# A change to a kernel

A Trainium2 kernel in raw Bass. Each change is traced through the code before it is run; then its result is given, and at the end why.

## The inputs

From the reference program:

~~~python
kernel_name = 'mk_sandwich_d1_jaxref_r8_e312d3'
~~~

The reference program's inputs, by name, type and shape:

~~~text
L0_attn_x: float32 [16, 256, 128]
L0_attn_W_qkv: float32 [128, 384]
L0_attn_b_qkv: float32 [384]
L0_attn_W_out: float32 [128, 128]
L0_attn_b_out: float32 [128]
L0_ffn_Wfc_s: float32 [128, 512]
L0_ffn_bfc_s: float32 [512]
L0_ffn_Wproj_s: float32 [512, 128]
L0_ffn_bproj_s: float32 [128]
L0_ffn_Wr: float32 [128, 8]
L0_ffn_Wfc: float32 [8, 128, 512]
L0_ffn_bfc: float32 [8, 512]
L0_ffn_Wproj: float32 [8, 512, 128]
L0_ffn_bproj: float32 [8, 128]
~~~

## The kernel

This version passes the check below. Parts that the changes do not touch are left out, as marked.

~~~python
import struct
from contextlib import ExitStack
import concourse.bass as bass
from concourse import mybir
ALU = mybir.AluOpType
ACT = mybir.ActivationFunctionType
F32 = mybir.dt.float32
BF16 = mybir.dt.bfloat16
F32R = mybir.dt.float32r
I32 = mybir.dt.int32
U32 = mybir.dt.uint32
AX_X = mybir.AxisListType.X
P = 128
D = 128
H, E = 16, 8
L = 256
TILES = 4
STEP = TILES * P
# ... lines 19 to 33 left out
def sandwich_kernel(nc, x, w_qkv, b_qkv, w_out, b_out, wfc_s, bfc_s, wproj_s, bproj_s, wr, wfc, bfc, wproj,
# ... lines 35 to 38 left out
    NS = TOKENS // STEP
# ... lines 40 to 59 left out
    with ExitStack() as ctx:
# ... lines 61 to 69 left out
        before = sb("before", [P, P], BF16)
# ... lines 71 to 85 left out
        def early(*shape):
# ... lines 87 to 89 left out
            part = shared[:, taken[0]:taken[0] + size]
            taken[0] += size
            if len(shape) == 2:
                return part.rearrange("p (a b) -> p a b", a=shape[0])
            if len(shape) == 3:
                return part.rearrange("p (a b c) -> p a b c", a=shape[0], b=shape[1])
            return part
# ... lines 97 to 142 left out
        KV = sb("KV", [P, E, STEP])
# ... lines 144 to 148 left out
        qn = early(STEP)
        Z = sb("Z", [P, E, STEP])
        attn = early(TILES, D)
        rows_of_step = [sb(f"rows{n}", [P, 2, TILES, ROW]) for n in range(2)]
        xn2 = sb("xn2", [P, TILES, D])
# ... lines 154 to 189 left out
        kvz = [w[:].rearrange("p a t -> p (a t)") for w in (KV, Z)]
# ... lines 191 to 209 left out
        bK = bV[0]
# ... lines 211 to 227 left out
        names = """waited x_first x_second w_first w_rest bias_in rows_in b2_in bias_parts packed_w packed_b
            consts setup_pe setup_dve setup_act ln0_late k_copied k_eps
            ln0_mv ln0_st ve0_ready pow0_done ln0_rstd xn_first kv_last xn_ready t0_done xnt_ready q_mm k_mm v_mm q_read k_read v_ready qk_ready
            kv_prod kc_ready kv_sum p_ready den_done den_inv rden_ready exp_done qn_ready z0_ready z_ready z1_ready out_done
# ... lines 232 to 251 left out
        def over_blocks(eng, step, extra=0, first=1):
            def one(b, n, t):
                step(b, n, lambda k: t - (k > n))
            for b in range(first * NBUF):
                one(b, b % NBUF, b // NBUF)
            with eng.Fori(first, NB // NBUF) as t:
# ... lines 258 to 279 left out
        def from_on(b, first):
            return not isinstance(b, int) or b >= first
        def store(sp, g, done, count):
            sp.wait_ge(s[done], count)
# ... lines 284 to 286 left out
        def _(sp):
# ... lines 288 to 295 left out
            for k, src in enumerate((b_out, bproj_s)):
                sp.dma_start(bias_raw[0:96:32, k],
                             src.rearrange("(o d) -> o d", o=1).broadcast_to([3, D])).then_inc(s["rows_in"], 16)
# ... lines 299 to 314 left out
            sp.dma_start(b12[:, :, CH:CH + D], bproj.rearrange("(o e) d -> o e d", o=1).broadcast_to([P, NE, D])
# ... lines 316 to 341 left out
                sp.wait_ge(s["scattered"], 16 * 2 * TILES * COUNTED)
                sp.wait_ge(s["scattered_late"], 16 * 2 * TILES * (NS - COUNTED))
                sp.wait_ge(s["table_ready"], 2)
            def load_weights(b, n):
                who = sp.value_load(table[0:1, bass.ds(b, 1)], min_val=0, max_val=NE - 1)
                if from_on(b, NBUF):
                    sp.wait_ge(s["blk_yr"], b - NBUF + 1)
                    alone(sp)
                if isinstance(b, int) and b == NBUF // 2:
                    sp.wait_ge(s["out_done"], NS)
                sp.dma_start(wb[n], packed[bass.ds(who, 1), :, :].rearrange("e p n -> p (e n)")
                             ).then_inc(wb_in[n], 16)
            def load_block(b, n, turn):
                if isinstance(b, int) and b == CLOSES_AT:
                    lists_closed()
                if isinstance(b, int) and b == 0:
                    load_weights(0, 0)
                    load_weights(1, 1)
                    sp.wait_ge(s["scattered"], 16 * 2 * TILES * COUNTED)
                elif not isinstance(b, int) or b > 1:
                    load_weights(b, n)
                at = sp.value_load(table[0:1, bass.ds(b + NB, 1)], min_val=0,
                                   max_val=NE * LIST + (SPARE - 1) * BLK)
                sp.dma_start(xb[n][:], lists[bass.ds(at, BLK), :].rearrange("(c p) n -> p c n", p=P)
                             ).then_inc(xb_in[n], 16)
                if isinstance(b, int) and CLOSED - NE < b <= CLOSED:
                    close_list(b - 1 - CLOSED + NE)
            over_blocks(sp, load_block, first=3)
            for n in range(NBUF):
                sp.wait_ge(blk_scat[n], 32 * ((NB - n + NBUF - 1) // NBUF))
            for n, (j, k) in enumerate(PIECES):
                g, a, b = j // TILES, j % TILES, j % TILES + k
# ... lines 374 to 386 left out
        def _(pool):
# ... lines 388 to 411 left out
            def root0(a, b, count):
                g.tensor_tensor(rstd0[:, a:b], ve0[:, a:b], neg_half[:, 0:b - a], ALU.pow
                                ).then_inc(s["pow0_done"], 1)
                pool.wait_ge(s["pow0_done"], count)
                g.tensor_tensor(shift0[:, a:b], neg_mean0[:, a:b], rstd0[:, a:b], ALU.mult
                                ).then_inc(s["ln0_rstd"], 1)
            def inv_std0_early():
                a, b = TILES, 4 * TILES
                pool.wait_ge(s["ln0_mv"], 4)
                g.tensor_scalar(ve0[:, a:b], mv0[:, a:b, 1], 1.0, LN_EPS, ALU.mult, ALU.add)
                g.tensor_scalar(neg_mean0[:, a:b], mv0[:, a:b, 0], -1.0, None, ALU.mult)
                g.tensor_scalar(neg_sum0[:, 0:b], mv0[:, 0:b, 0], -float(D), None, ALU.mult
# ... lines 424 to 426 left out
            def means_late():
                a = NT // 2
                pool.wait_ge(s["ln0_late"], 1)
                g.tensor_scalar(neg_mean0[:, a:], sum0[:], -1.0 / D, None, ALU.mult)
                g.tensor_scalar(neg_sum0[:, a:], sum0[:], -1.0, None, ALU.mult).then_inc(s["ln0_late"], 1)
            def inv_std0_late():
                a = NT // 2
                pool.wait_ge(s["ln0_late"], 3)
                g.tensor_scalar(ve0[:, a:], sq0[:], 1.0 / D, LN_EPS, ALU.mult, ALU.add).then_inc(s["ve0_ready"], 1)
# ... lines 436 to 442 left out
            def inv_std2(count):
                pool.wait_ge(s["sq_done"], count)
                alone(pool)
                g.tensor_scalar(ve[:, 2], sq2[:], 1.0 / D ** 3, LN_EPS, ALU.mult, ALU.add)
                g.tensor_scalar(neg_mean[:, 2], neg_sum2[:], 1.0 / D, None, ALU.mult).then_inc(s["ve2_ready"], 1)
                pool.wait_ge(s["ve2_ready"], count)
                g.tensor_tensor(rstd[:, 2], ve[:, 2], neg_half[:, 0:TILES], ALU.pow).then_inc(s["pow2_done"], 1)
                pool.wait_ge(s["pow2_done"], count)
                g.tensor_tensor(shift[:, 2], neg_mean[:, 2], rstd[:, 2], ALU.mult).then_inc(s["ln2_rstd"], 1)
            def inv_std(which, count):
                pool.wait_ge(s[f"ln{which}_mv"], count)
                g.tensor_tensor(ve[:, which], mv[:, which, :, 1], ln_eps[:], ALU.add)
                g.tensor_tensor(neg_mean[:, which], mv[:, which, :, 0], minus_one[:], ALU.mult
                                ).then_inc(s[f"ve{which}_ready"], 1)
                pool.wait_ge(s[f"ve{which}_ready"], count)
                g.tensor_tensor(rstd[:, which], ve[:, which], neg_half[:, 0:TILES], ALU.pow
                                ).then_inc(s[f"pow{which}_done"], 1)
                pool.wait_ge(s[f"pow{which}_done"], count)
                g.tensor_tensor(shift[:, which], neg_mean[:, which], rstd[:, which], ALU.mult
# ... lines 462 to 497 left out
            def scatters(i, first, last):
                if first == 0:
# ... lines 500 to 502 left out
                pos, rows = pos_of_step[second_set(i)], rows_of_step[second_set(i)]
                landed = s["scattered_late"] if isinstance(i, int) and i - 2 >= COUNTED else s["scattered"]
                for m in range(first, last):
                    g.indirect_dma_start(
                        out=lists, out_offset=bass.IndirectOffsetOnAxis(ap=pos[:, m:m + 1], axis=0),
                        in_=rows[:, m // TILES, m % TILES, :], in_offset=None).then_inc(landed, 16)
            def route_gaps(i):
# ... lines 510 to 512 left out
            def route_chosen(i):
# ... lines 514 to 517 left out
            def last_pairs(i):
# ... lines 519 to 521 left out
                for pair in range(3 if from_on(i, FREE) else 2, 4):
                    pool.wait_ge(vr_in[pair], 64 * (i + 1))
                    g.tensor_tensor(KV[:, 2 * pair:2 * pair + 2], keys.unsqueeze(1).broadcast_to([P, 2, STEP]),
                                    vr[:, 2 * pair:2 * pair + 2], ALU.mult).then_inc(s["kv_last"], 1)
# ... lines 526 to 529 left out
            def route_placed(i):
                pool.wait_ge(s["place_ready"], i - 1)
                if from_on(i, 3):
                    pool.wait_ge(s["pos_ready"], i - 2)
                g.tensor_tensor(placed[:], onehot[:], place[:].unsqueeze(1).broadcast_to([P, 2, TILES, NE]),
                                ALU.mult).then_inc(s["placed_ready"], 1)
                g.tensor_tensor(chosen_acc[:], chosen_acc[:], chosen[:], ALU.add
                                ).then_inc(s["acc_ready"], 1)
            def iteration(i, head, tail, nxt, routed):
                if isinstance(i, int) and i == 1:
                    last_pairs(1)
                if tail:
                    inv_std(1, i)
                if isinstance(i, int) and i == 0:
                    inv_std0_early()
                if nxt and routed:
                    route_gaps(i)
                if isinstance(i, int) and i == 0:
                    means_late()
                if head and not (isinstance(i, int) and i == 1):
                    last_pairs(i)
                if nxt and routed:
                    route_chosen(i)
                if tail:
                    pool.wait_ge(s["attn_ready"], i)
                    sum_of_x1(i)
                    Xs = X[:, bass.ds(TILES * (i - 1), TILES), :]
# ... lines 557 to 577 stand in the diff
                if routed:
                    scatters(i, 0 if head else 1, 2 * TILES)
            all_iterations(pool, iteration)
            def scatter_block(b, n, turn):
                if isinstance(b, int) and b == 2:
                    scatters(NS + 1, 0, 2 * TILES)
                last = isinstance(b, int) and b >= NB - HALVED
                if last:
                    pool.wait_ge(s["half_yr"], b + 1 - NB + HALVED)
                else:
                    pool.wait_ge(s["blk_yr"], b + 1)
                    alone(pool)
                for c in range(2):
# ... lines 591 to 597 left out
            def residual(g, first, last):
                a, b = TILES * g + first, TILES * g + last
# ... lines 600 to 607 left out
        def _(act):
# ... lines 609 to 615 left out
            a.activation(neg_ident[:], ident[:], ACT.Copy, scale=-1.0)
            def normal(which, dst, src, ready, count, total=None):
                act.wait_ge(s[f"ln{which}_rstd"], count)
# ... lines 619 to 659 left out
            def rows_to_project(st, again):
                act.wait_ge(s["t0_done"], st + 1)
                if again:
                    act.wait_ge(s["v_mm"], st)
                a.activation(xn_t[:], bT[:], ACT.Copy).then_inc(s["xnt_ready"], 1)
            def k_maps(st):
                act.wait_ge(s["k_mm"], st + 1)
                a.activation(r_qk[:, 1], bB[:], ACT.Relu, bias=bk_col)
                act.wait_ge(s["v_ready"], st + 1)
                a.activation(bE[:], bB[:], ACT.Exp, bias=bk_col).then_inc(s["k_read"], 1)
            def q_maps(st):
                act.wait_ge(s["q_mm"], st + 1)
                act.wait_ge(s["qk_ready"], 2 * st)
                a.activation(e_qk[:, 0], bA[:], ACT.Exp, bias=bq_scaled[:], scale=E ** -0.5)
                a.activation(r_qk[:, 0], bA[:], ACT.Relu, bias=bq_scaled[:],
                             scale=E ** -0.5).then_inc(s["q_read"], 1)
# ... lines 676 to 682 stand in the diff
                if again:
                    act.wait_ge(s["kv_prod"], prods(st, 0))
                    act.wait_ge(s["kv_last"], lasts(st))
                a.activation(vr[:, 0], (bV[1] if again else bH)[:], ACT.Identity, bias=bv_col).then_inc(s["v_ready"], 1)
            def first_maps():
                act.wait_ge(s["setup_dve"], 2)
                v_rows(0, False)
                act.wait_ge(s["k_mm"], 1)
                a.activation(e_qk[:, 1], bB[:], ACT.Exp, bias=bk_col).then_inc(s["k_copied"], 1)
                a.activation(r_qk[:, 1], bB[:], ACT.Relu, bias=bk_col).then_inc(s["k_read"], 1)
                act.wait_ge(s["q_mm"], 1)
                a.activation(e_qk[:, 0], bA[:], ACT.Exp, bias=bq_scaled[:], scale=E ** -0.5)
                a.activation(r_qk[:, 0], bA[:], ACT.Relu, bias=bq_scaled[:],
                             scale=E ** -0.5).then_inc(s["q_read"], 1)
            def copy_keys(st):
                act.wait_ge(s["kv_prod"], prods(st, 2))
                a.activation(keys, bK[:], ACT.Copy).then_inc(s["k_copied"], 1)
            def setup_weights():
                act.wait_ge(s["setup_pe"], 3)
                for half, bank in enumerate((bO, bV[1])):
                    ins = a.activation(wout_rot[:, 4 * half:4 * half + 4],
                                       bank[:].rearrange("p (a d) -> p a d", a=4), ACT.Copy)
                ins.then_inc(s["setup_act"], 1)
                act.wait_ge(s["w_rest"], 48)
                a.activation(w1s_hi[:], w1s_sb[:], ACT.Copy).then_inc(s["w1s_hi"], 1)
            act.wait_ge(s["w_first"], 32)
            for m in range(3):
                ins = a.activation(wqkv_sb[:, m], wqkv_raw[:, m * D:(m + 1) * D].rearrange("p (h e) -> p e h", h=H),
                                   ACT.Copy)
            ins.then_inc(s["setup_act"], 1)
            ln0_first()
            rows_to_project(0, False)
            first_maps()
            late_sums()
            copy_keys(0)
            def gelus(st, first, last, banks=(bH,) * CH):
                for c in range(first, last):
                    act.wait_ge(s["fc_done"], CH * st + c + 1)
                    a.activation(hs[:, c], banks[c][:], ACT.Gelu_apprx_tanh,
                                 bias=bias_cols[:, NE * CH + c:NE * CH + c + 1]).then_inc(s["gelu_done"], 1)
            def shared_out(st):
                act.wait_ge(s["sh_done"], st + 1)
                a.activation(SH[:, bass.ds(TILES * st, TILES), :], bA[:].rearrange("p (t d) -> p t d", t=TILES),
                             ACT.Copy).then_inc(s["sh_read"], 1)
            def rows_of(i):
                act.wait_ge(s["xn2_ready"], i - 1)
# ... lines 729 to 736 stand in the diff
                             ).then_inc(s["rows_ready"], 1)
            def rest_of_x(i):
                if from_on(i, 3):
                    act.wait_ge(s["fc_done"], CH * (i - 2))
                act.wait_ge(s["xt2_rest"], i - 1)
                a.activation(xt2_lo[:], bT[:], ACT.Copy).then_inc(s["xt2_lo"], 1)
            def attention_out(i):
                if from_on(i, 2):
                    act.wait_ge(s["sq_done"], i - 1)
                normal(1, lambda j: attn[:, j], lambda j: bO[:, j * D:(j + 1) * D], "attn_ready", i, attn_sum)
            def second_norm(i):
                if from_on(i, 2):
                    act.wait_ge(s["t2_done"], i - 1)
                    act.wait_ge(s["rows_ready"], i - 1)
                normal(2, lambda j: xn2[:, j], lambda j: Xt(i - 1, j), "xn2_ready", i)
            def second_input(i, bank=bT):
                act.wait_ge(s["t2_done"], i)
                a.activation(xt2[:], bank[:], ACT.Copy).then_inc(s["xt2_ready"], 1)
            def iteration(i, head, tail, nxt, routed):
                if not head:
                    rest_of_x(i)
                    rows_of(i)
                    gelus(i - 2, 0, CH, spread_h)
                    return
                if routed:
# ... lines 762 to 779 stand in the diff
                a.activation(rden8[:], rden[:].unsqueeze(2).broadcast_to([P, TILES, E, H]), ACT.Copy
                             ).then_inc(s["rden_ready"], 1)
# ... lines 782 to 791 stand in the diff
                    shared_out(i - 2)
                if nxt:
                    v_rows(i + 1, True)
                    k_maps(i + 1)
                if tail:
                    squares_of_x1(i)
                if nxt:
                    q_maps(i + 1)
                if routed:
                    rows_of(i)
                if isinstance(i, int) and i == 0:
                    late_squares()
                if tail:
# ... lines 805 to 809 left out
                    a.activation(xt2_hi[:], bT[:], ACT.Copy)
                    second_input(i)
            all_iterations(act, iteration)
            def step(b, n, turn):
# ... lines 814 to 816 left out
                if not isinstance(b, int) or b < NB:
# ... lines 818 to 820 left out
                    a.activation(w_hi[n % 2][:], wb[n][:, 0:HID], ACT.Copy).then_inc(s["blk_whi"], 1)
# ... lines 822 to 845 left out
            def shared_in(g):
# ... lines 847 to 850 left out
                a.activation(fin_bank[g][:], SH[:, TILES * g:TILES * (g + 1)].rearrange("p t d -> p (t d)"),
                             ACT.Copy).then_inc(s["fin_sh"], 1)
# ... lines 853 to 870 left out
        def _(pe):
            t = nc.tensor
            def warm_up(n, bank=bH):
                for _ in range(n):
                    t.matmul(bank[:].rearrange("p (t d) -> p t d", t=TILES), zeros[:],
                             zeros[:].unsqueeze(1).broadcast_to([P, TILES, D]), start=True, stop=True)
# ... lines 877 to 887 left out
            warm_up(1, bK)
# ... lines 889 to 893 left out
            def add_bias(bank, which):
                t.matmul(bank[:].rearrange("p (t d) -> p t d", t=TILES), ones3[:],
                         bias3[:, which].unsqueeze(1).broadcast_to([P, TILES, D]), start=True, stop=False,
# ... lines 897 to 937 left out
            def fc(st, c, again, bank):
                if bank is pair_h[c] and c >= 2:
                    pe.wait_ge(s["gelu_done"], CH * st + c - 1)
                elif again:
                    pe.wait_ge(s["gelu_done"], CH * st)
                hi, lo = [part[:, c * P:(c + 1) * P] for part in (w1s_hi, w1s_lo)]
# ... lines 944 to 946 left out
            def proj(st, c):
                pe.wait_ge(s["gelu_done"], CH * st + c + 1)
                for j in range(TILES):
                    ins = t.matmul(bA[:, j * D:(j + 1) * D], hs[:, c, j * P:(j + 1) * P], w2s_sb[:, c],
                                   start=False, stop=True, skip_group_check=True)
                if c == CH - 1:
                    ins.then_inc(s["sh_done"], 1)
            def k_plus_eps(st):
                pe.wait_ge(s["k_read"], st + 1)
                t.matmul(bE[:], ones3[:], feat3[:].broadcast_to([P, STEP]), start=False, stop=True,
                         skip_group_check=True).then_inc(s["k_eps"], 1)
            def proj_bias(st):
                if isinstance(st, int) and st + 2 < NS or not isinstance(st, int):
                    pe.wait_ge(s["q_read"], st + 3)
                if from_on(st, 1):
                    pe.wait_ge(s["sh_read"], st)
                add_bias(bA, 1)
            def out_part(st, part):
# ... lines 965 to 973 stand in the diff
                        ins = t.matmul(bO[:, j * D:(j + 1) * D], Z[:, d, j * P:(j + 1) * P], wout_rot[:, d],
                                       start=False, stop=True, skip_group_check=True)
                if part == 4:
                    ins.then_inc(s["out_done"], 1)
            def logits(i):
                if isinstance(i, int) and i == NS:
                    pe.wait_ge(s["kv_sum"], 4 * NS)
                elif isinstance(i, int) and i > NS:
                    pe.wait_ge(s["acc_ready"], i - 2)
                else:
                    pe.wait_ge(s["k_read"], i + 1)
                for j in range(TILES):
                    ins = t.matmul(ps_lg(i)[:, j * NE:(j + 1) * NE], xt2[:, j * P:(j + 1) * P], wr_sb[:],
                                   start=True, stop=True)
                ins.then_inc(s["lg_done"], 1)
            def ranks(i):
# ... lines 990 to 993 left out
                for j in range(TILES - 1):
                    n = TILES - 1 - j
                    t.matmul(rk[:, j + 1:, :], ones_bf[:],
                             chosen[:, j, :].unsqueeze(1).broadcast_to([P, n, NE]), start=False, stop=False,
                             skip_group_check=True)
                for j in range(TILES):
                    ins = t.matmul(rk, ones_bf[:], chosen_acc[:, j, :].unsqueeze(1).broadcast_to([P, TILES, NE]),
# ... lines 1001 to 1006 left out
            def iteration(i, head, tail, nxt, routed):
# ... lines 1008 to 1011 left out
                if not head:
# ... lines 1013 to 1024 left out
                    for c in range(CH):
                        proj(i - 2, c)
                    return
                if routed:
# ... lines 1029 to 1037 left out
                if head:
                    pe.wait_ge(s["k_read"], i + 1)
                    pe.wait_ge(s["p_ready"], i + 1)
                    if routed:
                        pe.wait_ge(s["lg_read"], i - 1)
                    t.matmul(ps_den, ones3[:], eps3[:].broadcast_to([P, TILES * H]), start=True, stop=False,
                             skip_group_check=True)
                    for j in range(TILES):
                        ins = t.matmul(ps_den[:, j * H:(j + 1) * H], pden[:, j * P:(j + 1) * P], head_ones[:],
                                       start=False, stop=True, skip_group_check=True)
                    ins.then_inc(s["den_done"], 1)
                if routed:
                    fc(i - 2, 2, ga, pair_h[2])
                    fc(i - 2, 3, ga, pair_h[3])
                if not again:
                    warm_up(9)
                if nxt:
                    ln0_transposes(i + 1)
                if isinstance(i, int) and i == 1:
# ... lines 1057 to 1063 stand in the diff
                        ins = t.transpose(bB[:, j * P:(j + 1) * P],
# ... lines 1065 to 1070 stand in the diff
                if nxt:
                    project(i + 1)
                if again:
                    pe.wait_ge(s["attn_ready"], i)
                else:
                    pe.wait_ge(s["setup_act"], 2)
                add_bias(bO, 0)
                if isinstance(i, int) and i == 1:
                    warm_up(12)
                if not nxt:
                    pe.wait_ge(s["gelu_done"], CH * (NS - 2))
                    warm_up(6, bV[1])
                    pe.wait_ge(s["acc_ready"], COUNTED)
# ... lines 1084 to 1089 left out
                if not nxt:
                    warm_up(8, bV[1])
                out_part(i, 1)
                if nxt:
# ... lines 1094 to 1096 left out
                if tail:
                    if nxt:
                        pe.wait_ge(s["xnt_ready"], i + 2)
                    pe.wait_ge(s["xn2_ready"], i)
                    transposes(xn2, "t2_done")
                out_part(i, 4)
                if tail:
# ... lines 1104 to 1121 left out
            def first_layer(b, n, turn):
# ... lines 1123 to 1130 left out
                for c in range(CH):
                    w = [part[m % 2][:, c * P:(c + 1) * P] for part in (w_hi, w_lo)]
# ... lines 1133 to 1162 left out
            def step(b, n, turn):
                at = b if isinstance(b, int) else -1
                if at == 2:
# ... lines 1166 to 1170 left out
                    transposes(xn2, "t2_done", bS)
# ... lines 1172 to 1187 left out
            def cleared(g):
                t.matmul(fin_bank[g][:].rearrange("p (t d) -> p t d", t=TILES), zeros[:],
                         zeros[:].unsqueeze(1).broadcast_to([P, TILES, D]), start=True, stop=False,
# ... lines 1191 to 1212 left out
            for c in range(CH):
                proj(NS - 1, c)
# ... lines 1215 to 1220 left out
        def _(dve):
# ... lines 1222 to 1226 left out
            def mean_var(which, count):
                dve.wait_ge(s[f"ln{which}_st"], count)
# ... lines 1229 to 1246 left out
            v.tensor_scalar(neg_mean0[:, 0:TILES], mv0[:, 0:TILES, 0], -1.0, None, ALU.mult
# ... lines 1248 to 1256 left out
            v.tensor_scalar(bq_scaled[:], bS[:, 64:65], E ** -0.5, None, ALU.mult).then_inc(s["setup_dve"], 1)
# ... lines 1258 to 1263 left out
            dve.wait_ge(s["x_second"], 16)
            ln0_sums(1)
            dve.wait_ge(x_in[0], 16)
            ln0_sums(2)
            ln0_sums(3)
            for st in range(1, 4):
                ln0_mean_var(st)
            links = [0]
            def link(ins):
                links[0] += 1
                ins.then_inc(s["tab"], 1)
                dve.wait_ge(s["tab"], links[0])
            link(v.memset(bS[:], PAIR_OF_ONES))
# ... lines 1277 to 1283 stand in the diff
                v.tensor_tensor(KV[:, 2 * pair:2 * pair + 2], bK[:].unsqueeze(1).broadcast_to([P, 2, STEP]),
                                vr[:, 2 * pair:2 * pair + 2], ALU.mult).then_inc(s["kv_prod"], 1)
            def sums(i, part):
                if part == 3 or part == 2 and not from_on(i, FREE):
                    dve.wait_ge(s["kv_last"], lasts(i) + (1 if from_on(i, FREE) else part - 1))
                else:
                    dve.wait_ge(s["kv_prod"], prods(i, part + 1))
                w = KV[:, 2 * part:2 * part + 2].rearrange("p a t -> p (a t)")
# ... lines 1292 to 1303 stand in the diff
            def logits_in(i):
                dve.wait_ge(s["lg_done"], i - 1)
                v.tensor_copy(lg[:], ps_lg(i).rearrange("p (t e) -> p t e", t=TILES)).then_inc(s["lg_read"], 1)
            def route_top(i):
                dve.wait_ge(s["lg_read"], i - 1)
                if from_on(i, 3):
                    dve.wait_ge(s["idx_ready"], i - 2)
# ... lines 1311 to 1316 stand in the diff
                    v.max_index(topi[:, j], top[:, j], lg[:, j]).then_inc(s["top_ready"], 1)
            def route_gaps(i):
                g = gap[:, bass.ds(TILES * (i - 2), TILES)]
                v.tensor_tensor(g, top[:, :, 1], top[:, :, 0], ALU.subtract).then_inc(s["idx_ready"], 1)
            def route_hot(i):
                dve.wait_ge(s["top_ready"], 2 * TILES * (i - 1))
                v.tensor_tensor(onehot[:], topi[:, :, 0:2].rearrange("p t k -> p k t").unsqueeze(3)
                                .broadcast_to([P, 2, TILES, NE]),
                                iota8[:].unsqueeze(1).unsqueeze(1).broadcast_to([P, 2, TILES, NE]),
                                ALU.is_equal).then_inc(s["hot_ready"], 1)
            def route_chosen(i):
                dve.wait_ge(s["hot_ready"], i - 1)
                if from_on(i, 3):
                    dve.wait_ge(s["rank_done"], i - 2)
                v.tensor_tensor(chosen[:], onehot[:, 0], onehot[:, 1], ALU.add).then_inc(s["chosen_ready"], 1)
            def route_place(i):
                dve.wait_ge(s["rank_done"], i - 1)
                v.tensor_tensor(place[:], ps_rank(i).rearrange("p (t e) -> p t e", t=TILES),
                                list_base[:].unsqueeze(1).broadcast_to([P, TILES, NE]),
                                ALU.add).then_inc(s["place_ready"], 1)
            def route_placed(i):
                if i <= NS:
                    v.tensor_tensor(chosen_acc[:], chosen_acc[:], chosen[:], ALU.add
                                    ).then_inc(s["acc_ready"], 1)
                dve.wait_ge(s["place_ready"], i - 1)
                v.tensor_tensor(placed[:], onehot[:], place[:].unsqueeze(1).broadcast_to([P, 2, TILES, NE]),
                                ALU.mult).then_inc(s["placed_ready"], 1)
            def route_pos(i):
                dve.wait_ge(s["placed_ready"], i - 1)
                if from_on(i, 3) and not second_set(i):
                    dve.wait_ge(s["scattered"], 16 * 2 * TILES * (min(i - 2, COUNTED) if isinstance(i, int) else i - 2))
                pos = pos_of_step[second_set(i)]
                with nc.allow_low_precision(reason="one term of each sum is a row number, the others are zero"):
# ... lines 1350 to 1356 stand in the diff
                dve.wait_ge(s["cnt_done"], n)
                v.tensor_copy(cnt[:], (bB if n == 1 else bS)[0:1, 0:NE]).then_inc(s["cnt_read"], 1)
            M = LIST // BLK - 1
            def list_blocks(counts, compare):
                link(v.tensor_tensor(full16[:], counts.unsqueeze(2).broadcast_to([1, NE, M]), steps16[:], compare))
                link(v.tensor_reduce(nblk[:], full16[:], AX_X, ALU.add))
            def block_experts(first, last, ends_of):
                k = last - first
                link(v.tensor_tensor(past[:, 0:k], bnum[:, 0:k], ends_of.unsqueeze(1).broadcast_to([1, k, NE]),
                                     ALU.is_ge))
                link(v.tensor_reduce(tabf[:, first:last], past[:, 0:k], AX_X, ALU.add))
                link(v.tensor_scalar(tabf[:, first:last], tabf[:, first:last], float(NE - 1), None, ALU.min))
            def block_rows(first, last):
                k, at = last - first, tabf[:, NB + first:NB + last]
                link(v.tensor_tensor(pastj[:, 0:k], past[:, 0:k], jump[:].unsqueeze(1).broadcast_to([1, k, NE]),
                                     ALU.mult))
# ... lines 1373 to 1375 left out
                v.tensor_copy(table[:, first:last], tabf[:, first:last])
                v.tensor_copy(table[:, NB + first:NB + last], at).then_inc(s["table_ready"], 1)
            def early_table():
# ... lines 1379 to 1381 left out
                link(v.tensor_tensor_scan(cum[:], one8[:], nblk[:], 0.0, ALU.mult, ALU.add))
                link(v.tensor_scalar(cum_done[:, 1:], cum[:], float(EARLY), None, ALU.min))
                v.tensor_scalar(first_row[:], one8[:, 0:1], 0.0, None, ALU.mult)
                link(v.tensor_tensor(done[:, 0:NE], cum_done[:, 1:], cum_done[:, 0:NE], ALU.subtract))
                link(v.tensor_scalar(jump[:], done[:, 0:NE], -float(BLK), float(LIST), ALU.mult, ALU.add))
                block_experts(0, EARLY, cum_done[:, 1:])
                block_rows(0, EARLY)
            def late_table(part):
                if part == 1:
                    list_blocks(cnt[:], ALU.is_gt)
                    link(v.tensor_tensor(nblk[:], nblk[:], done[:, 0:NE], ALU.subtract))
                if part == 2:
                    v.tensor_tensor(step_up[:], done[:, 1:], done[:, 0:NE], ALU.subtract)
                    v.tensor_scalar(first_row[:], done[:, 0:1], float(BLK), None, ALU.mult)
                    link(v.tensor_tensor_scan(cum[:], one8[:], nblk[:], 0.0, ALU.mult, ALU.add))
                    link(v.tensor_tensor(step_up[:], step_up[:], nblk[:], ALU.subtract))
                    link(v.tensor_scalar(jump[:], step_up[:], float(BLK), float(LIST), ALU.mult, ALU.add))
                if part == 3:
                    block_experts(EARLY, NB, cum[:])
                if part == 4:
                    block_rows(EARLY, NB)
            def iteration(i, head, tail, nxt, routed):
                again = from_on(i, 1)
                alone_here = routed and not nxt
                if not head:
# ... lines 1407 to 1411 left out
                if head and not again:
# ... lines 1413 to 1417 left out
                    v.tensor_tensor(bK[:], e_qk[:, 1], r_qk[:, 1], ALU.add).then_inc(s["qk_ready"], 1)
                    dve.wait_ge(s["qk_ready"], 1)
                    v.tensor_tensor_scan(KC[:], keep[:], bK[:], 0.0, ALU.mult, ALU.add).then_inc(s["kc_ready"], 1)
# ... lines 1421 to 1424 left out
                elif head:
# ... lines 1426 to 1430 left out
                    v.scalar_tensor_tensor(out=bK[:], in0=bE[:], scalar=1.0 + FEAT_EPS, in1=r_qk[:, 1],
                                           op0=ALU.min, op1=ALU.add).then_inc(s["qk_ready"], 1)
                    dve.wait_ge(s["qk_ready"], 2 * i + 2)
                    v.tensor_tensor_scan(KC[:], keep[:], bK[:], 0.0, ALU.mult,
                                         ALU.add).then_inc(s["kc_ready"], 1)
                if head:
                    dve.wait_ge(s["kc_ready"], i + 1)
                    if again:
                        dve.wait_ge(s["den_done"], i)
                    v.scalar_tensor_tensor(out=pden[:], in0=q0[:], scalar=FEAT_EPS, in1=KC[:], op0=ALU.add,
                                           op1=ALU.mult).then_inc(s["p_ready"], 1)
                    prod(i, 0)
                    prod(i, 1)
                    sums(i, 0)
                if tail:
                    dve.wait_ge(s["out_done"], i)
# ... lines 1447 to 1456 stand in the diff
                if routed:
                    route_hot(i)
                if alone_here:
                    route_chosen(i)
                if head:
                    dve.wait_ge(s["den_done"], i + 1)
                    if again:
                        dve.wait_ge(s["rden_ready"], i)
                    v.reciprocal(rden[:].rearrange("p t h -> p (t h)"), ps_den).then_inc(s["den_inv"], 1)
                    if from_on(i, FREE):
                        prod(i, 2)
                    sums(i, 1)
                if head:
                    dve.wait_ge(s["exp_done"], i + 1)
                    dve.wait_ge(s["kv_prod"], prods(i + 1, 0))
# ... lines 1472 to 1498 stand in the diff
                if not nxt:
                    early_table()
            dve.wait_ge(s["consts"], 4)
            all_iterations(dve, iteration)
            def list_ends():
                dve.wait_ge(s["cnt_read"], 2)
                link(v.tensor_tensor(tabf[:, 2 * NB:2 * NB + NE], cnt[:], list_base[0:1, :], ALU.add))
                v.tensor_copy(ends[:], tabf[:, 2 * NB:2 * NB + NE]).then_inc(s["ends_ready"], 1)
            DIAG_LAG = 8
            LATE = 5
            def final_gates():
                dve.wait_ge(s["gate_exp"], 1)
                v.tensor_scalar(gates[:, 0], gates[:, 1], 1.0, None, ALU.add).then_inc(s["gate_w"], 1)
# ... lines 1512 to 1514 left out
                v.tensor_tensor(gates[:, 1], gates[:, 1], gates[:, 0], ALU.mult).then_inc(s["gate_w"], 1)
                dve.wait_ge(s["gate_w"], 3)
            def both_gates(n):
# ... lines 1518 to 1522 left out
                v.tensor_tensor(dst, ident[:].unsqueeze(1).broadcast_to([P, 2, P]), w.broadcast_to([P, 2, P]),
                                ALU.mult).then_inc(s["diag_ready"], 1)
            def step(b, n, turn):
                if not isinstance(b, int) or b < NB:
                    dve.wait_ge(s["blk_tp"], b + 1)
                    if from_on(b, 2):
                        dve.wait_ge(s["blk_fc"], b - 1)
                    v.tensor_copy(x_hi[n % 2][:], blk_t[n % 2]).then_inc(s["blk_xhi"], 1)
                    dve.wait_ge(s["blk_whi"], b + 1)
                    v.tensor_tensor(w_lo[n % 2][:], wb[n][:, 0:HID], w_hi[n % 2][:].bitcast(F32), ALU.subtract
                                    ).then_inc(s["blk_wlo"], 1)
                    dve.wait_ge(s["blk_xhi"], b + 1)
# ... lines 1535 to 1541 stand in the diff
                    route_place(NS + 1)
                    route_placed(NS + 1)
                    route_pos(NS + 1)
                    list_ends()
                if from_on(b, 2):
                    m = (n - 2) % NBUF
                    halves = isinstance(b, int) and b - 2 >= NB - HALVED
                    if halves:
                        dve.wait_ge(s["half_mm2"], b - 1 - NB + HALVED)
                    else:
                        dve.wait_ge(s["blk_mm2"], b - 1)
                    if from_on(b, NBUF + 2):
                        dve.wait_ge(blk_scat[m], 32 * turn(2))
# ... lines 1555 to 1561 left out
                    else:
                        v.tensor_tensor(yb[m][:], y_bank(b, m)[:, 0:2 * D].rearrange("p (r d) -> p r d", r=2),
                                        wb[m][:, B2_AT:WROW].unsqueeze(1).broadcast_to([P, 2, D]),
# ... lines 1565 to 1571 left out
            over_blocks(dve, step, extra=2, first=2)
# ... lines 1573 to 1588 left out
            def final_shift(g):
                m = g % 3
                dve.wait_ge(s["fin_own"], g + 1)
                v.scalar_tensor_tensor(out=shift[:, m], in0=mv[:, m, :, 0], scalar=-1.0, in1=rstd[:, m],
                                       op0=ALU.mult, op1=ALU.mult).then_inc(s["fin_shift"], 1)
# ... lines 1594 to 1602 left out
            for j in range(TILES):
                ins = v.tensor_scalar(SH[:, TILES * g + j], fin_bank[g][:, j * D:(j + 1) * D], mv[:, m, j, 0:1],
                                      rstd[:, m, j:j + 1], ALU.subtract, ALU.mult)
# ... lines 1606 to 1632 left out
~~~

## The check

Each version is built for the chip and then run in the instruction-level simulator with its race detector on. The run must end, and the outputs must be finite and agree with the reference within bounds. A version can fail by a data race, a semaphore race, a deadlock, NaN or inf, wrong values, a read of memory that it has not written, or a refusal by the build. The simulator fills memory that was never written with NaN and refuses most reads of bytes that still belong to an earlier tile.

## Change 1, to the kernel above

~~~diff
--- before.py
+++ after.py
@@ -557,21 +557,24 @@
                     g.tensor_tensor(Xs, Xs, attn[:], ALU.add).then_inc(s["x1_ready"], 1)
                 if not head:
                     scatters(i, 0, 1)
-                if tail and not nxt:
                     inv_std2(i)
-                if nxt:
+                if head:
                     pool.wait_ge(s["kv_sum"], 4 * i + 1)
                     pool.wait_ge(s["qn_copied"], i + 1)
                     if from_on(i, 1):
                         pool.wait_ge(s["out_done"], i)
                     g.tensor_tensor(Z[:, 0], KV[:, 0], qn[:], ALU.mult).then_inc(s["z0_ready"], 1)
+                if nxt:
                     g.tensor_tensor(Z[:, 1], KV[:, 1], qn[:], ALU.mult).then_inc(s["z1_ready"], 1)
+                if nxt and routed:
+                    route_placed(i)
+                if nxt:
+                    pool.wait_ge(s["kv_sum"], 4 * i + 2)
+                    g.tensor_tensor(Z[:, 2], KV[:, 2], qn[:], ALU.mult).then_inc(s["z1_ready"], 1)
                 if isinstance(i, int) and i == 0:
                     fill_pads()
                     rest_of_weights()
-                if nxt and routed:
-                    route_placed(i)
-                if tail and nxt:
+                if tail and head:
                     inv_std2(i)
                 if isinstance(i, int) and i == 1:
                     inv_std0_late()
@@ -676,7 +679,7 @@
             def copy_queries(st):
                 act.wait_ge(s["qn_ready"], st + 1)
                 if from_on(st, 1):
-                    act.wait_ge(s["z1_ready"], st)
+                    act.wait_ge(s["z1_ready"], 2 * st)
                 a.activation(qn[:], bK[:], ACT.Copy).then_inc(s["qn_copied"], 1)
             def v_rows(st, again):
                 act.wait_ge(s["v_mm"], st + 1)
@@ -729,8 +732,7 @@
                 if from_on(i, 3) and not second_set(i):
                     act.wait_ge(s["scattered"], 16 * 2 * TILES * (min(i - 2, COUNTED) if isinstance(i, int) else i - 2))
                 rows = rows_of_step[second_set(i)]
-                for k in range(2):
-                    a.activation(rows[:, k, :, 0:D], xn2[:], ACT.Copy)
+                a.activation(rows[:, :, :, 0:D], xn2[:].unsqueeze(1).broadcast_to([P, 2, TILES, D]), ACT.Copy)
                 dst = dest[:, i - 2] if isinstance(i, int) else \
                     dest[:, bass.ds(i - 2, 1)].rearrange("p o k t -> p (o k) t")
                 a.activation(rows[:].bitcast(I32)[:, :, :, D:ROW].rearrange("p k t o -> p k (t o)"), dst, ACT.Copy
@@ -762,18 +764,16 @@
                     rest_of_x(i)
                 if nxt:
                     ln0_apply(i + 1)
-                if head and from_on(i, 1):
-                    copy_keys(i)
                 if routed and nxt:
                     act.wait_ge(s["lg_done"], i - 1)
                     if from_on(i, 3):
                         act.wait_ge(s["top_ready"], 2 * TILES * (i - 2))
                     a.activation(lg[:], ps_lg(i).rearrange("p (t e) -> p t e", t=TILES), ACT.Copy
                                  ).then_inc(s["lg_read"], 1)
+                if head and from_on(i, 1):
+                    copy_keys(i)
                 if routed:
                     gelus(i - 2, 0, CH, pair_h)
-                if nxt and from_on(i, 1):
-                    rows_to_project(i + 1, True)
                 act.wait_ge(s["den_inv"], i + 1)
                 if from_on(i, 1):
                     act.wait_ge(s["exp_done"], i)
@@ -782,10 +782,11 @@
                 if isinstance(i, int) and i == 0:
                     rows_to_project(1, True)
                     setup_weights()
+                elif nxt:
+                    rows_to_project(i + 1, True)
                 if tail:
                     attention_out(i)
-                if nxt:
-                    copy_queries(i)
+                copy_queries(i)
                 if nxt and routed:
                     a.activation(warm[:], one8[:], ACT.Exp)
                 if routed:
@@ -965,9 +966,9 @@
                 own = isinstance(st, int) and st == NS - 1
                 if part == 0:
                     pe.wait_ge(s["z0_ready"], st + 1)
-                elif part == 1 and not own:
-                    pe.wait_ge(s["z1_ready"], st + 1)
-                else:
+                if part in (1, 2) and not own:
+                    pe.wait_ge(s["z1_ready"], 2 * st + part)
+                if part > 1 or own and part:
                     pe.wait_ge(s["z_ready"], 3 * st + max(part - 1, 1))
                 for d in ((0,), (1,), (2, 3), (4, 5), (6, 7))[part]:
                     for j in range(TILES):
@@ -1057,7 +1058,6 @@
                     warm_up(14)
                 if routed:
                     proj(i - 2, 0)
-                    proj(i - 2, 1)
                 if head:
                     pe.wait_ge(s["rden_ready"], i + 1)
                     for j in range(TILES):
@@ -1065,6 +1065,7 @@
                                           rden8[:, j].rearrange("p e h -> p (e h)"), ident[:])
                     ins.then_inc(s["exp_done"], 1)
                 if routed:
+                    proj(i - 2, 1)
                     proj(i - 2, 2)
                     ranks(i)
                     proj(i - 2, 3)
@@ -1277,7 +1278,7 @@
             link(v.memset(bS[:].rearrange("p (s l) -> p s l", l=L // 2)[:, :, 0:1], ZERO_AND_ONE))
             def prod(i, pair):
                 if pair == 0 and from_on(i, 1):
-                    dve.wait_ge(s["z1_ready"], i)
+                    dve.wait_ge(s["z1_ready"], 2 * i)
                 if pair == 2:
                     dve.wait_ge(s["k_copied"], i + 3)
                 dve.wait_ge(vr_in[pair], (64 if pair else 32) * (i + 1))
@@ -1292,12 +1293,9 @@
                 v.tensor_tensor_scan(w, ps_keep, w, 0.0, ALU.mult, ALU.add).then_inc(s["kv_sum"], 1)
             def zed(i, part):
                 dve.wait_ge(s["kv_sum"], 4 * i + part + 1)
-                if part == 1 and not (isinstance(i, int) and i == NS - 1):
+                if part == 1:
                     dve.wait_ge(s["qn_copied"], i + 1)
-                if part == 0:
-                    v.tensor_tensor(Z[:, 0], KV[:, 0], bK[:], ALU.mult).then_inc(s["z0_ready"], 1)
-                    return
-                first = 1 if part == 1 and isinstance(i, int) and i == NS - 1 else 2 * part
+                first = 2 * part if part > 1 else 1 if isinstance(i, int) and i == NS - 1 else 3
                 n = 2 * part + 2 - first
                 v.tensor_tensor(Z[:, first:first + n], KV[:, first:first + n],
                                 bK[:].unsqueeze(1).broadcast_to([P, n, STEP]), ALU.mult).then_inc(s["z_ready"], 1)
@@ -1311,6 +1309,7 @@
                 alone(dve)
                 for j in range(TILES):
                     v.max(top[:, j], lg[:, j]).then_inc(s["top_ready"], 1)
+            def route_index(i):
                 dve.wait_ge(s["top_ready"], 2 * TILES * (i - 2) + TILES)
                 alone(dve)
                 for j in range(TILES):
@@ -1350,7 +1349,7 @@
                     v.tensor_reduce(pos[:], placed[:].rearrange("p k t e -> p (k t) e"), AX_X,
                                     ALU.add).then_inc(s["pos_ready"], 1)
             def route(i):
-                for part in (logits_in, route_top, route_gaps, route_hot, route_chosen, route_place,
+                for part in (logits_in, route_top, route_index, route_gaps, route_hot, route_chosen, route_place,
                              route_placed, route_pos):
                     part(i)
             def count(n):
@@ -1447,10 +1446,12 @@
                     sums_of(1, lambda j: bO[:, j * D:(j + 1) * D])
                 if alone_here:
                     logits_in(i)
+                if routed:
+                    route_top(i)
                 if tail:
                     mean_var(1, i)
                 if routed:
-                    route_top(i)
+                    route_index(i)
                 if alone_here:
                     dve.wait_ge(s["acc_ready"], i - 2)
                     route_gaps(i)
@@ -1472,27 +1473,24 @@
                     dve.wait_ge(s["k_copied"], i + 3)
                     v.scalar_tensor_tensor(out=bK[:], in0=q0[:], scalar=FEAT_EPS, in1=bB[:], op0=ALU.add,
                                            op1=ALU.mult).then_inc(s["qn_ready"], 1)
-                if routed:
+                if alone_here:
                     route_place(i)
-                if alone_here:
                     route_placed(i)
-                if not nxt:
-                    count(1)
                 if head:
                     dve.wait_ge(s["qn_ready"], i + 1)
                     if again:
                         dve.wait_ge(s["out_done"], i)
-                    if not nxt:
-                        zed(i, 0)
+                    sums(i, 2)
+                    if routed and nxt:
+                        route_place(i)
                     if alone_here:
+                        count(1)
                         route_pos(i)
-                    sums(i, 2)
-                    if not nxt:
                         zed(i, 1)
                     sums(i, 3)
-                    if routed and nxt:
-                        route_pos(i)
                     if nxt:
+                        if routed:
+                            route_pos(i)
                         zed(i, 1)
                     zed(i, 2)
                     zed(i, 3)
@@ -1535,7 +1533,7 @@
                     v.tensor_tensor(x_lo[n % 2][:], blk_t[n % 2], x_hi[n % 2][:].bitcast(F32), ALU.subtract
                                     ).then_inc(s["blk_tr"], 1)
                 if isinstance(b, int) and b == 3:
-                    for part in (logits_in, route_top, route_gaps, route_hot, route_chosen):
+                    for part in (logits_in, route_top, route_index, route_gaps, route_hot, route_chosen):
                         part(NS + 1)
                 if isinstance(b, int) and b == 4:
                     count(2)
~~~

### Trace

1. The hunks, in order.
 - Pool iteration: `inv_std2(i)` is placed under `if not head` and again under `tail and head`. Z[0] now runs for every head step. A new Z[2] multiply increments `z1_ready`. `route_placed` moves between Z[1] and Z[2].
 - `copy_queries`: the wait becomes `2 * st`.
 - `rows_of`: two copies become one broadcast copy.
 - Act iteration: `copy_keys` goes after the `lg` copy, `rows_to_project` after `rden8`, and `copy_queries` runs for every head step.
 - PE `out_part`: new waits on `z1_ready`.
 - PE iteration: `proj(i-2,1)` goes after the `rden8` transposes.
 - DVE `prod`: the wait becomes `2 * i`.
 - DVE `zed`: part 0 is gone, and part 1 covers Z[3], or Z[1:4] in the last step.
 - `route_top` is split into `route_top` and `route_index`, and both lists of parts gain the new name.
 - DVE iteration: `route_top` goes before `mean_var`; `route_place`, `count(1)` and `route_pos` move.

2. Counts on `z1_ready`. Each nxt step adds two on Pool, first Z[1], then Z[2].
 - Step 0 gives 1 and 2; a middle step 5 gives 11 and 12; step NS-2 ends at 2(NS-1).
 - PE waits `2 * st + part`: part 1 of step 5 waits for 11, part 2 for 12.
 - Step NS-1 is `own` and skips these waits.
 - `copy_queries(NS-1)` waits for 2(NS-1), which is reached exactly.
 - Only Pool increments. Every Q7 core takes the instructions in order, so the second completion implies the first. The counts agree.

3. Counts on `z_ready`. DVE adds three per step, for `zed` 1, 2 and 3.
 - PE part 2 waits 3st+1 (Z[3]; Z[2] comes from `z1_ready`), part 3 waits 3st+2, part 4 waits 3st+3.
 - For `own`, part 1 waits 3st+1, which covers Z[1:4]. Part 0 waits only on `z0_ready`.
 - `first = 2 * part if part > 1 else 1 if ... else 3` gives n = 1 or 3, so every slice of Z is written once per step.

4. Are Z[2] and KV[2] hazardous now that Pool touches them?
 - RAW: `pool.wait_ge(s["kv_sum"], 4 * i + 2)` follows `sums(i, 1)`, which scans KV[2:4].
 - WAR on Z[2]: the `out_done` wait for i stands earlier on Pool.
 - WAR on KV[2]: `prod(i, 0)` waits `z1_ready >= 2 * i`, and `prod(i, 1)` is later on the same DVE queue.
 - qn: the next `copy_queries` waits for 2·st, so all three Pool reads are done.

5. Does bK in PSUM collide in the last step, where Act now copies it too? The Trainium skill's PSUM page says that two engines on one bank and quadrant collide, reads against reads included. Between `qn_ready` and `zed(i, 1)` DVE runs `sums(i, 2)`, `count(1)` and `route_pos`. They use KV, ps_keep, bB and placed. `zed` part 1 now always has `dve.wait_ge(s["qn_copied"], i + 1)`, so DVE's reads of bK start after Act's. The printed PE warm-ups in that step use bV[1], while bK is bV[0]. No overlap.

6. Is there a cycle in the last step?
 - Pool's Z[0] waits `kv_sum` 4i+1 and `qn_copied`, after `attn_ready` i.
 - Act gives `attn_ready`, then copies the queries after DVE's `qn_ready`. `attention_out` needs Pool's `inv_std(1, i)`, which precedes this on Pool, and `sq_done` i-1 from the previous trip.
 - PE waits `acc_ready` COUNTED before left-out lines; DVE's `route_placed` increments it before `count(1)`, as before.
 - `count(1)` needs `cnt_done`. Even if `out_part(i, 0)` comes first on PE, it needs only Pool's Z[0], which does not depend on `count`.
 - `inv_std2` of step NS-1 now follows Z[0]; `squares_of_x1` follows `copy_queries` on Act, and neither waits for `inv_std2`. No cycle.

7. Does `route_placed` inside Pool's Z sequence close one in a middle step? It waits `place_ready` i-1. DVE reaches `route_place` after `sums(i, 2)`, which needs products already issued or Pool's earlier `last_pairs`. It then needs `rank_done` from PE, whose chosen input comes from Pool's earlier `route_chosen`. PE reaches `ranks` before any `out_part(i, ...)`, so Z[2] is not needed. DVE's `route_pos` comes after `sums(i, 3)`, so Pool's later Z[2] holds nothing up. WAR on `place` and `onehot`: `route_pos` of the previous trip waited `placed_ready`.

8. Routing split. `top_ready` still gains TILES from max and TILES from max_index. `route_index` waits 2·TILES·(i-2)+TILES and so sees the maxima. `route_top` waits `lg_read` before `mean_var`. Act's `lg` copy precedes `attention_out`, and PE's logits rest on the previous trip's xt2 and on `k_read`, so the earlier position does not need `mean_var`. Both printed lists of parts include the new part.

9. Act order.
 - `copy_keys` after the `lg` copy: `lg_done` does not depend on this step's `copy_keys`, and DVE's `prod(i, 2)` and Pool's `last_pairs` wait later in the chain.
 - `rows_to_project` after `rden8`: PE issues the `ln0` transposes first and waits `rden_ready` after `proj(i-2, 0)`. Act gives `rden_ready` without the projection copy, and `project(i+1)` comes after both.
 - Step 0 keeps its own call and the `elif` takes the rest, so `xnt_ready` gains one per step.

10. `proj(i-2, 1)` after the transposes accumulates into bA, while they write bB. `sh_done` stays on the last c. The merged `rows_of` copy writes [P, 2, TILES, D], three free dims, with a zero-step source; both halves get xn2 before the increment.

11. `inv_std2` counts. Under `not head`, trip NS calls it once as a tail trip, and head trips with tail call it once, so `ve2_ready`, `pow2_done` and `ln2_rstd` keep one per trip.

12. Does anything reuse qn's bytes? `qn = early(STEP)` lies in `shared`, and qn is now live in step NS-1, where it was not before. The lines that place late buffers over `shared` are left out. The printed reuse of KV and Z waits `out_done` NS, which follows Z[0] through PE. `attn`, also from `early`, is live at least as long.

13. The traced waits close every printed hazard. The riskiest new access is Pool's read of qn and KV[0] in the last step, closed by `qn_copied`, `kv_sum` and, for later overwrites in the printed lines, `out_done`. The residue is the unseen layout of `shared`. The forecast is a pass.

Verdict before the run: it passes the check (chance of passing: 80 in 100).

### Result

The version failed with a data race.

~~~text
RaceCondition: Single-core race (core 0)
WRITE(KV) without proper synchronization with prior op READ(KV) which is Pool instruction #226, but this WRITE is only synchronized with Pool instructions through #223. The current op is SDMA packets on HWDGE queue of SP (qSPDynamicHW) engines 0,1,2,3,4,5,6,7,8,9,10,11,12,13,14,15 (#141 on engine 0).
Prior Instruction I-1583 :  PL TensorTensor wait:S[out_done]>=7 out=[dt.float32@Z_set:[[4096, 128], [1, 512]]] in=[dt.float32@KV_set:[[4096, 128], [1, 512]], dt.float32@shared_set+5120:[[8192, 128], [1, 512]]] op=AluOpType.mult  update:S[z0_ready]++1
Current Instruction I-223 :  SP DMACopy out=[dt.float32@KV_set:[[4096, 128], [1, 1156]], R64[SP_bcreg0_lo:SP_bcreg0_hi]] in=[dt.float32@packed_weights_set:R[SP_tmp_221][[1156, 128], [1, 1156]], R64[SP_bcreg0_lo:SP_bcreg0_hi]] queue=qSPDynamicHW mode=Copy oob_is_err=True cce_op=AluOpType.bypass single_packet=False ant_dge_precooked=True  update:S[wb_in0]+=16
~~~

## Trying a fix

SP's weight DMA into `wb[0]` (`wb_in0`, 1156 floats) lies over the start of `KV`. The prior access is Pool's `Z[:, 0]` multiply in the last head step, with `out_done` >= 7, reading `KV[:, 0]`. SP is synchronized with Pool only through #223, and the read is #226. The change widened this multiply from `if nxt` to `if head`, moving the last step's read from DVE's `zed(i, 0)` to Pool. SP's older ordering likely follows DVE through left-out waits, so it misses Pool. Step 12 credits the `out_done` NS wait, but `load_weights` takes that only at `NBUF // 2`, after the first weights. SP must wait for the last `z0_ready`, count NS, before `load_weights(0, 0)`; that also orders its later loads. Waiting for all of `out_done` there would demand more than this read needs.

~~~diff
--- before.py
+++ after.py
@@ -356,4 +356,5 @@
                     lists_closed()
                 if isinstance(b, int) and b == 0:
+                    sp.wait_ge(s["z0_ready"], NS)
                     load_weights(0, 0)
                     load_weights(1, 1)
~~~

Pool adds one to `z0_ready` per head step, so NS is reached exactly when the last read of `KV[:, 0]` and `qn` is complete. That multiply precedes Pool's scatters of its step and needs no later SP load, so no cycle appears. The total is unchanged, since DVE's former last increment is now Pool's. The remaining risk is another left-out reuse of `KV` or `shared` that is ordered only after DVE. A pass is likely. Chance of passing: 84 in 100.

The patched version passed the check.

The run confirms that the `z0_ready` wait orders SP's overwrite after Pool's read; the patched version was not run on a chip. It cures the fault and keeps all of the change. What it gives up is any overlap of block 0's load, and of SP's work queued behind it, with that product. The cause's "likely follows DVE through left-out waits" is a guess that the run does not test. The run reports no further race; the placing of `wb` and SP's wait for the early table are left out, so neither can be checked from the printed lines.

## Why change 1 failed

The rule comes from the message: an overwrite must be ordered after the completed read, on whichever engine that read runs.

Before the change DVE did the last step's Z[0] multiply ahead of `early_table()`, whose `table_ready` increment follows on the same queue. SP's wait for the early table is among lines left out, so that protection is likely, not shown.

A chip could be harmed: the Trainium skill's architecture page calls unsynchronised access by independent engines a real hazard. Whether timing would ever hit it was not run.

The trace in hindsight. Step 12 went wrong: "The printed reuse of KV and Z waits `out_done` NS, which follows Z[0] through PE." That wait stands under `if isinstance(b, int) and b == NBUF // 2`, so it does not guard `load_weights(0, 0)`. The step looked for reuse of qn's bytes and accepted this line for KV without reading its condition. Step 13 then relied on it.

Step 4 tested KV[2] and Z[2] against the next trip's writers. Step 13 named Pool's read of KV[0] in the last step among the riskiest accesses, but, apart from the misread line of step 12, no step traced it against its next writer, which there is SP rather than `prod`. The printed `kvz`, `load_weights` and `load_block` pointed at that overwrite, and `z0_ready` had a printed waiter only in PE's `out_part`. The exact placing of `wb` is left out.

Step 8 is also loose: for i equal to NS, `logits` waits `kv_sum` 4·NS, not `k_read`. That does not alter its finding.

Step 5 lists too little between `qn_ready` and `zed(i, 1)`: under `alone_here`, DVE also runs `route_place(i)`, which reads `ps_rank(i)`, and `route_placed(i)`. The bank of `ps_rank(i)` is not printed, so the step did not show that these stay clear of Act's read of bK. Step 3's "n = 1 or 3" holds only for `zed` part 1; parts 2 and 3 have n = 2, and each slice is still written once.

To carry over. When the last read of a buffer moves to another engine, find the next writer of those bytes, here a DMA into reused storage, and check that its wait chain includes the new reader's completion. Read the condition on any wait credited with this for the first writes, not only for later ones.
